# A change to a kernel

A Trainium2 kernel in raw Bass. Each change is traced through the code before it is run; then its result is given, and at the end why.

## The inputs

From the reference program:

~~~python
kernel_name = 'mk_adaln_attn_ffn_d1_seqx_r8_685fd6'
~~~

The reference program's inputs, by name, type and shape:

~~~text
x: float32 [128, 32, 256]
cond_2048: float32 [128, 256]
L0_cond_W_ih: float32 [256, 768]
L0_cond_W_hh: float32 [256, 768]
L0_cond_b_ih: float32 [768]
L0_cond_b_hh: float32 [768]
L0_attn_Wq: float32 [256, 256]
L0_attn_bq: float32 [256]
L0_attn_Wk: float32 [256, 256]
L0_attn_bk: float32 [256]
L0_attn_Wv: float32 [256, 256]
L0_attn_bv: float32 [256]
L0_attn_Wo: float32 [256, 256]
L0_attn_bo: float32 [256]
L0_cond2_coupling: float32 [256, 256]
L0_cond2_bias: float32 [256]
L0_ffn_w_gate: float32 [832, 256]
L0_ffn_w_up: float32 [832, 256]
L0_ffn_w_down: float32 [256, 832]
~~~

## The kernel

This version passes the check below. Parts that the changes do not touch are left out, as marked.

~~~python
import math
from contextlib import ExitStack
import concourse.bass as bass
from concourse import mybir
F32 = mybir.dt.float32
BF16 = mybir.dt.bfloat16
FP16 = mybir.dt.float16
F32R = mybir.dt.float32r
ALU = mybir.AluOpType
ACT = mybir.ActivationFunctionType
X = mybir.AxisListType.X
T = 32
B = 128
NI = 832
NK = 7
DT = 0.01
EPSILON = 0.08
ALPHA = 0.7
BETA = 0.8
CLAMP = 20.0
HALF = 1536.0
MAGIC = 12582912.0 + 0x6600
TINY = 1e-5
def bulk_units():
    first = [("gi", 0, m) for m in range(6)]
    at_step = []
    for t in range(T):
        n, i = divmod(t, 2)
        here = [("gi", n + 1, 3 * i + m) for m in range(3)] if n < 15 else []
        here += [("qk", n - 1, 2 * i + m) for m in range(2)] if n > 0 else []
        at_step.append(here)
    last = [("qk", 15, i) for i in range(4)]
    number = {u: i for i, u in enumerate(first + sum(at_step, []) + last)}
    return first, at_step, last, number
def build(nc, xT, condT, wih, whh, bih, bhh, wq, wk, wv, wo, bqkvo, coupT, cbias, wgT, wuT, wdT, out):
    c = DT / 2
    K1 = EPSILON * c
    A = K1 * BETA
    SH = ALPHA / BETA
    n2 = 1 - A + A * A
    n3 = 1 - 2 * A * n2
    U = 3 / K1
# ... lines 43 to 50 left out
    with ExitStack() as ctx:
        def sb(name, shape, dt=F32):
            return ctx.enter_context(nc.sbuf_tensor(name, shape, dt))
        def sem(name):
            return ctx.enter_context(nc.semaphore(name))
        PS = ctx.enter_context(nc.psum_tensor("PS", [128, 8, 512], F32))
# ... lines 57 to 71 left out
        ones = sb("ones", [128, 128])
        wsum = sb("wsum", [128, 4])
        wmean = sb("wmean", [128, 4])
# ... lines 75 to 77 left out
        kp = lambda d: d.rearrange("(k p) n -> p k n", p=128)
        halves = lambda a: a.rearrange("p (k n) -> p k n", k=2)
        two = lambda a: a.rearrange("p (m n) -> p m n", m=2)
        raw = lambda a: a.bitcast(F32R)
# ... lines 82 to 86 left out
        wo_s = halves(wrk[:, 832:1344])
        coup = halves(h_s[:, 0, 832:1344])
# ... lines 89 to 91 left out
        stages = [k_s[:, 0, 0:1792], k_s[:, 1, 0:1792], h_s[:, 1, 0:1792]]
        w_src = [stages[0][:, 0:2 * NI], stages[1][:, 0:2 * NI], stages[2]]
# ... lines 94 to 103 left out
        PR, PN, PZ = PS[:, 0, 0:256], PS[:, 1, 0:256], PS[:, 2, 0:256]
        cut = lambda at, n: halves(part[:, at:at + n])
        v_hi, v_lo = ([cut(at, 1024), cut(at + 2048, 1024)] for at in (0, 1024))
        wv_hi, wv_lo, wo_hi, wo_lo = cut(5120, 512), cut(5632, 512), cut(8192, 512), cut(8704, 512)
        f_hi, f_lo = ([a] * 7 + [b] for a, b in ((cut(6144, 1024), v_hi[0]), (cut(7168, 1024), v_lo[0])))
        Vs = [big[:, 1024 * r:1024 * (r + 1)].rearrange("p (g n) -> p g n", g=4) for r in range(2)]
        PT = [big[:, 2048 + 512 * r:2560 + 512 * r] for r in range(2)]
        Sc, Sm, Ee, Pn = (big[:, 6144 + 512 * i:6656 + 512 * i].rearrange("p (u n) -> p u n", u=16)
                          for i in range(4))
# ... lines 113 to 123 left out
        def take(n):
            if pos[0] + n > areas[0].shape[1]:
                areas.pop(0)
                pos[0] = 0
            at = pos[0]
            pos[0] += n
            return areas[0][:, at:at + n]
# ... lines 131 to 157 left out
        x1n = [k_s[:, 1, 1792 + 256 * r:2048 + 256 * r] for r in range(2)]
        drive_done = lambda t: 4 * (t // 4) + 4 if t else 2
        by416 = lambda a: a.rearrange("p (s n) -> p s n", s=2)
        q_at = lambda i, a, n=1: sm_[:, 8 * (i % 4) + a:8 * (i % 4) + a + n]
        h_at = lambda i, a, n=1: sm_[:, 32 + 8 * (i % 4) + a:32 + 8 * (i % 4) + a + n]
        wide = lambda a, n: a.broadcast_to([128, n])
        ld_wih = [sem(f"ld_wih{i}") for i in range(3)]
        ld_whh = [sem(f"ld_whh{i}") for i in range(3)]
        ld_x0 = [sem("ld_x0a"), sem("ld_x0b")]
        ld_x = [None] + [sem(f"ld_x{n}") for n in range(1, 8)]
        ld_b, ld_cond, ld_ba, ld_wqk, ld_wv, ld_cb = (
            sem(n) for n in ("ld_b", "ld_cond", "ld_ba", "ld_wqk", "ld_wv", "ld_cb"))
        ld_wo, ld_coup, ld_wd = sem("ld_wo"), sem("ld_coup"), sem("ld_wd")
        ld_w = [sem("ld_wg"), sem("ld_wu")]
        s_const = sem("s_const")
        s_bg, s_wih, s_wqk, s_x1 = sem("s_bg"), sem("s_wih"), sem("s_wqk"), sem("s_x1")
        s_xhi, s_xlo = sem("s_xhi"), sem("s_xlo")
        s_r, s_n, s_z = sem("s_r"), sem("s_n"), sem("s_z")
        s_ar, s_u, s_v, s_az, s_a, s_h = (sem(n) for n in ("s_ar", "s_u", "s_v", "s_az", "s_a", "s_h"))
        s_sr, s_tn, s_sz, s_so = sem("s_sr"), sem("s_tn"), sem("s_sz"), sem("s_so")
        s_hi, s_hb, s_hlo, s_hlo31 = sem("s_hi"), sem("s_hb"), sem("s_hlo"), sem("s_hlo31")
        s_bulk, s_gi, s_qk, s_qka = sem("s_bulk"), sem("s_gi"), sem("s_qk"), sem("s_qka")
        s_wv, s_vs0, s_wo, s_vhi, s_split = (
            sem(n) for n in ("s_wv", "s_vs0", "s_wo", "s_vhi", "s_split"))
        s_pv7 = sem("s_pv7")
        s_S, s_Vp, s_pv, s_o = sem("s_S"), sem("s_Vp"), sem("s_pv"), sem("s_o")
        s_V, s_sc, s_e, s_fhi = sem("s_V"), sem("s_sc"), sem("s_e"), sem("s_fhi")
        s_mx, s_sm, s_sum, s_ri, s_P, s_PT, s_F, s_add = (
            sem(n) for n in ("s_mx", "s_sm", "s_sum", "s_ri", "s_P", "s_PT", "s_F", "s_add"))
        s_wz, s_abs, s_wsum, s_wmean, s_wrec, s_wrnd, s_wtop, s_wq, s_wd = (
            sem(n) for n in ("s_wz", "s_abs", "s_wsum", "s_wmean", "s_wrec", "s_wrnd", "s_wtop", "s_wq", "s_wd"))
# ... lines 189 to 203 left out
        def slot_free(e, u):
            if number[u] >= 5:
                kind, a, b = numbered[number[u] - 5]
                if kind == "gi":
                    e.wait_ge(s_gi, 6 * a + b + 1)
                else:
                    e.wait_ge(s_qk, 4 * a + b + 1)
        bulk_bank = lambda u: PS[:, 3 + number[u] % 5, 0:256]
        def sync(sp):
            xv = xT.rearrange("(k p) t b -> p k t b", p=128)
            x0 = x_s[:, :, 0:512].rearrange("p k (t b) -> p k t b", b=B)
            wcut = lambda a, i: a[:, :, 256 * i:256 * (i + 1)]
            sp.dma_start(wcut(wih_s, 0), wcut(kp(wih), 0)).then_inc(ld_wih[0], 16)
            for k in range(2):
                sp.dma_start(x0[:, k, 0:2], xv[:, k, 0:2, :]).then_inc(ld_x0[0], 16)
            for i in (1, 2):
                sp.dma_start(wcut(wih_s, i), wcut(kp(wih), i)).then_inc(ld_wih[i], 16)
            sp.dma_start(bi[:, :], bih).then_inc(ld_b, 16)
            sp.dma_start(bh[:, :], bhh).then_inc(ld_b, 16)
            sp.dma_start(cond[:, :, :], kp(condT)).then_inc(ld_cond, 16)
            for i in (0, 2):
                sp.dma_start(wcut(whh_s, i), wcut(kp(whh), i)).then_inc(ld_whh[i], 16)
            for k in range(2):
                sp.dma_start(x0[:, k, 2:4], xv[:, k, 2:4, :]).then_inc(ld_x0[1], 16)
            sp.dma_start(wcut(whh_s, 1), wcut(kp(whh), 1)).then_inc(ld_whh[1], 16)
            sp.dma_start(ba[:, :, :], bqkvo).then_inc(ld_ba, 16)
            for i, w in enumerate((wq, wk)):
                sp.dma_start(wqk_s[:, i], kp(w)).then_inc(ld_wqk, 16)
            sp.dma_start(wv_s[:, :, :], kp(wv)).then_inc(ld_wv, 16)
            for n in range(1, 8):
                dst = x_s[:, :, n * 512:(n + 1) * 512].rearrange("p k (t b) -> p k t b", b=B)
                for k in range(2):
                    sp.dma_start(dst[:, k], xv[:, k, 4 * n:4 * n + 4, :]).then_inc(ld_x[n], 16)
            sp.dma_start(cb[:, :], cbias).then_inc(ld_cb, 16)
            sp.wait_ge(s_z, T)
            sp.dma_start(wo_s, kp(wo)).then_inc(ld_wo, 16)
            sp.wait_ge(s_Vp, 8)
            sp.dma_start(coup, kp(coupT)).then_inc(ld_coup, 16)
            for i, w in enumerate((wgT, wuT)):
                sp.dma_start(halves(w_src[i]), kp(w)).then_inc(ld_w[i], 16)
            wdv = stages[2].rearrange("p (k n) -> p k n", k=NK)
            sp.dma_start(wdv[:, 0:6], wdT[0:768, :].rearrange("(k p) n -> p k n", p=128)).then_inc(ld_wd, 16)
            sp.dma_start(wdv[0:64, 6], wdT[768:832, :]).then_inc(ld_wd, 16)
            for i in range(T):
                if i < T - 3:
                    sp.wait_ge(s_out, i + 1)
                else:
                    sp.wait_ge(s_outv, i - T + 4)
                sp.dma_start(out[:, i, :], ob[i % 2]).then_inc(s_st[i % 2], 16)
            sp.wait_ge(s_st[0], 16 * 16)
            sp.wait_ge(s_st[1], 16 * 16)
        def tensor(pe):
            def bulk_unit(u):
                kind, a, b = u
                p = bulk_bank(u)
# ... lines 259 to 284 left out
            def keep_warm(bank, n):
                for i in range(n):
                    pe.matmul(PS[:, bank, 0:128], ones[:, :], ones[:, :], start=True, stop=True)
# ... lines 288 to 318 left out
                                  stop=False)
            pe.wait_ge(s_hlo, T - 1)
            pe.wait_ge(s_hlo31, 1)
            for u in last:
                w, m = divmod(u[2], 2)
                for k in range(2):
                    r = pe.matmul(bulk_bank(u), raw(wqk_hi[:, w, k, m * 128:(m + 1) * 128]), raw(h_lo[1][:, k, :]),
                                  start=False, stop=k == 1)
                r.then_inc(s_bulk, 1)
            def scores(i):
                if i:
                    pe.wait_ge(s_sc, i)
                else:
                    pe.wait_ge(s_qk, 61)
                    pe.wait_ge(s_qka, 3)
                for g in range(4):
                    for kk in range(2):
                        for j in range(4):
                            at = (4 * i + g) * 128 + 32 * j
                            for a in (0, 64):
                                r = pe.matmul(PS[quads[j], a // 64, (2 * g + kk) * 32:(2 * g + kk + 1) * 32],
                                              q_s[a:a + 64, kk, at:at + 32], k_s[a:a + 64, kk, at:at + 32],
                                              start=True, stop=True)
                r.then_inc(s_S, 1)
            def values(i, hf):
                hi, lo = v_hi[i % 2], v_lo[i % 2]
                if (i, hf) == (0, 0):
                    pe.wait_ge(s_wv, 2)
                    pe.wait_ge(s_vs0, 1)
                elif hf == 0:
                    pe.wait_ge(s_split, i)
                if (i, hf) != (0, 0):
                    pe.wait_ge(s_V, 2 * i + hf)
                for g in (2 * hf, 2 * hf + 1):
                    at = slice(g * 128, (g + 1) * 128)
                    passes = [(hi[:, k, at], w[:, k, :]) for w in (wv_lo, wv_hi) for k in range(2)]
                    passes += [(lo[:, k, at], wv_hi[:, k, :]) for k in range(2)]
                    for n, (x, w) in enumerate(passes):
                        if (i, g, n) == (0, 0, 4):
                            pe.wait_ge(s_vs0, 2)
                        r = pe.matmul(PS[:, 2, (g % 2) * 256:(g % 2) * 256 + 256], raw(x), raw(w), start=n == 0,
                                      stop=n == 5)
                r.then_inc(s_Vp, 1)
            def feats_of(i):
                pe.wait_ge(s_V, 2 * i + 2)
                if i == 7:
                    pe.wait_ge(s_sc, 8)
                elif i:
                    pe.wait_ge(s_F, 2 * i)
                pe.wait_ge(s_PT, i + 1)
                for js in ((0, 2), (1, 3)) if i == 7 else ((0, 1, 2, 3),):
                    if js == (1, 3):
                        r.then_inc(s_pv7, 1)
                        pe.wait_ge(s_pv7, 1)
                    for g in range(4):
                        for kk in range(2):
                            for j in js:
                                for a in (0, 64):
                                    hd = 2 * kk + a // 64
                                    r = pe.matmul(feats[i][a:a + 64, j, (4 * kk + g) * T:(4 * kk + g + 1) * T],
                                                  Vs[i % 2][quads[j], g, hd * 64:(hd + 1) * 64],
                                                  PT[i % 2][quads[j], unit(g, hd) * T:(unit(g, hd) + 1) * T],
                                                  start=True, stop=True)
                r.then_inc(s_pv, 1)
            def weight_sum(w):
                pe.wait_ge(s_abs, w + 1)
                pe.matmul(PS[:, 3, w:w + 1], ones[:, :], wsum[:, w:w + 1], start=True, stop=True).then_inc(s_wsum, 1)
            def project(i, m):
                bank, ms = out_bank(i, m), slice(m * 128, (m + 1) * 128)
                if (i, m) == (0, 0):
                    pe.wait_ge(s_wo, 2)
                elif m == 0 and i in (3, 4, 5):
                    pe.wait_ge(s_wmean, i - 2)
                elif (i, m) == (6, 0):
                    pe.wait_ge(s_add, 11)
                elif (i, m) == (6, 1):
                    pe.wait_ge(s_F, 14)
                elif bank == 3:
                    pe.wait_ge(s_add, 2 * i + m)
                elif i == 5:
                    pe.wait_ge(s_sc, 8)
                for k in range(2):
                    pe.wait_ge(s_F, 2 * i + k + 1)
                    passes = [(w[:, k, ms], of_g(x[:, k, :])) for w, x in ((wo_lo, f_hi[i]), (wo_hi, f_lo[i]), (wo_hi, f_hi[i]))]
                    for n, (w, x) in enumerate(passes):
                        r = pe.matmul(PS[:, bank, :], raw(w), raw(x), start=k == 0 and n == 0, stop=k == 1 and n == 2)
                r.then_inc(s_o, 1)
            for i in range(10):
                if i == 0:
                    values(0, 0)
                if i < 8:
                    scores(i)
                if 1 <= i < 8:
                    values(i, 0)
                if i == 8:
                    feats_of(7)
                if i >= 2:
                    if i in (5, 6, 7):
                        pe.wait_ge(s_add, 2 * (i - 2))
                        weight_sum(i - 5)
                    project(i - 2, 0)
                if i < 8:
                    values(i, 1)
                if i >= 2:
                    project(i - 2, 1)
                if 1 <= i < 8:
                    feats_of(i - 1)
            def add(m, w, x):
                return pe.matmul(PS[:, m, 0:128], w, x, start=False, stop=True, skip_group_check=True)
            def coupled(slot, scale=None, x=None):
                for m in range(2):
                    pe.wait_ge(s_seed, 2 * slot + m + 1)
                    pe.wait_ge(s_th, 2 * slot + 1)
                    add(m, coupU[:, 0, m * 128:(m + 1) * 128], cm(th[slot % 2], 0))
                    pe.wait_ge(s_th, 2 * slot + 2)
                    r = add(m, coupU[:, 1, m * 128:(m + 1) * 128], cm(th[slot % 2], 1))
                    if x is not None:
                        r = add(m, scale, cm(x, m))
                    r.then_inc(s_ps, 1)
            pe.wait_ge(s_add, 13)
            keep_warm(3, 9)
            pe.wait_ge(s_cp, 4)
            for t in range(T):
# ... lines 442 to 497 left out
                if t >= 2:
                    i = t - 2
                    if i == 0:
                        pe.wait_ge(s_add, 16)
                    else:
                        pe.wait_ge(s_x1k, i)
# ... lines 504 to 518 left out
            def turn_middle(i):
                pe.wait_ge(s_hqT, i)
                pe.wait_ge(s_hf, i + 1)
                for k in range(NK):
                    r = pe.transpose(ph[:, k * 128:(k + 1) * 128], low(hf[:, k * 128:(k + 1) * 128]), identh[:, :])
                r.then_inc(s_turnh, 1)
            def down(i, to=po):
                pe.wait_ge(s_hqT, i + 1)
                for k in range(NK):
                    r = pe.matmul(to, hqT[:, k, :], wd_q[:, k, :], start=k == 0, stop=k == NK - 1)
                r.then_inc(s_down, 1)
# ... lines 530 to 583 left out
        def scalar(ac):
            def gi_out(u):
                kind, n, m = u
                if n == 0 and m == 0:
                    ac.wait_ge(s_bg, 2)
                ac.wait_ge(s_bulk, number[u] + 1)
                ac.activation(gi[:, n % 2, m, :], bulk_bank(u), ACT.Identity, bias=bg[:, m:m + 1]).then_inc(s_gi, 1)
# ... lines 591 to 594 left out
            for t in range(T):
# ... lines 596 to 608 left out
                ac.wait_ge(s_h, t + 1)
                ac.activation(raw(h_hi[t // 2 % 2][:, :, t % 2 * B:(t % 2 + 1) * B]), hn, ACT.Copy).then_inc(s_hi, 1)
            ac.wait_ge(s_const, 1)
            ac.activation(wsum[:, 3:4], ones[:, 0:1], ACT.Exp)
            ac.wait_ge(s_hb, T)
            ac.activation(raw(v_hi[0]), h_s[:, :, 0:512], ACT.Copy).then_inc(s_vs0, 1)
            for u in (last[0], last[2], last[3]):
                kind, j, i = u
# ... lines 617 to 619 left out
                ac.activation(dst, bulk_bank(u).rearrange("p (t b) -> p t b", t=2), ACT.Identity,
                              bias=ba[:, w, m:m + 1]).then_inc(s_qka, 1)
            def keep_values(i, hf):
                if i >= 2 and hf == 0:
                    ac.wait_ge(s_pv, i - 1)
                ac.wait_ge(s_Vp, 2 * i + hf + 1)
                ac.activation(Vs[i % 2][:, 2 * hf:2 * hf + 2, :].rearrange("p g n -> p (g n)"), PS[:, 2, :],
                              ACT.Copy).then_inc(s_V, 1)
            def keep_scores(i):
                if i:
                    ac.wait_ge(s_sm, i)
                ac.wait_ge(s_S, i + 1)
                ac.activation(Sc.rearrange("p (r u) n -> p r (u n)", r=2), PS[:, 0:2, 0:256], ACT.Copy,
                              scale=0.5).then_inc(s_sc, 1)
            def keep_feats(i):
                if 0 < i < 7:
                    ac.wait_ge(s_o, 2 * i)
                ac.wait_ge(s_pv, i + 1)
                for kk in range(2):
                    ac.activation(raw(f_hi[i][:, kk, :]).rearrange("p (j n) -> p j n", j=4),
                                  feats[i][:, :, kk * 128:(kk + 1) * 128], ACT.Identity,
                                  bias=ba[:, 2, kk:kk + 1]).then_inc(s_fhi, 1)
            def weight_abs(w):
                ac.wait_ge(ld_wd if w == 2 else ld_w[w], 32 if w == 2 else 16)
                if w == 1:
                    ac.wait_ge(s_Vp, 8)
                if w == 2:
                    ac.wait_ge(s_wz, 1)
                    ac.wait_ge(s_Vp, 10)
                ac.activation(w_dst[w], w_src[w], ACT.Abs, accum_out=wsum[:, w:w + 1]).then_inc(s_abs, 1)
            def weight_round(w):
                if w == 0:
                    ac.wait_ge(s_mag, 1)
                ac.wait_ge(s_wrec, w + 1)
                ac.activation(w_src[w], w_src[w], ACT.Identity, scale=wscale[:, w:w + 1],
                              bias=mag[:, 0:1]).then_inc(s_wrnd, 1)
            for i in range(9):
                if i == 8:
                    keep_feats(7)
                if i < 8:
                    if i == 0:
                        keep_values(0, 0)
                    keep_scores(i)
                    if i:
                        keep_values(i, 0)
                    if i in (5, 6):
                        weight_round(i - 5)
                    if i:
                        ac.wait_ge(s_P, i)
                    ac.wait_ge(s_sm, i + 1)
                    ac.activation(Ee, Sm, ACT.Exp).then_inc(s_e, 1)
                    if 4 <= i < 7:
                        weight_abs(i - 4)
                    keep_values(i, 1)
                    if i == 0:
                        ac.wait_ge(ld_wo, 16)
                        ac.activation(raw(wo_hi), wo_s, ACT.Copy).then_inc(s_wo, 1)
                if 1 <= i < 8:
                    keep_feats(i - 1)
            def drive_block(n, k, a=0, b=512):
                ac.activation(drive[:, n % 2, k, a:b], x_s[:, k, n * 512 + a:n * 512 + b], ACT.Identity,
                              bias=cb[:, k:k + 1], scale=U).then_inc(s_dr, 1)
            def integers(i):
                if i == 0:
                    ac.wait_ge(s_mag, 2)
                ac.wait_ge(s_s1, i + 1)
                ac.activation(qf, pq, ACT.Identity, scale=q_at(i, 4), bias=mag[:, 0:1]).then_inc(s_qf, 1)
            def stage(slot):
                s = slot % 4
                src = qn[slot // 4 % 2] if s == 0 else qs[s - 1]
                for m in range(2):
                    if slot == 0:
# ... lines 692 to 694 left out
                    else:
                        ac.wait_ge(s_next, 2 * slot - 1 + m)
                    ac.activation(cm(th[slot % 2], m), cm(src, m), ACT.Tanh).then_inc(s_th, 1)
                if slot == 0:
                    ac.wait_ge(s_F, 16)
                ac.activation(sqP, src, ACT.Square, scale=math.sqrt(cube[s])).then_inc(s_sq, 1)
            for t in range(T):
                stage(4 * t)
                if t == 0:
                    weight_round(2)
                    ac.wait_ge(s_cb, 1)
                    ac.wait_ge(s_add, 16)
                    for k in range(2):
                        drive_block(0, k, 0, 128)
                    for k in range(2):
                        drive_block(0, k, 128, 512)
                if t >= 3:
                    i = t - 3
                    ac.wait_ge(s_s2, i + 1)
                    ac.activation(hf[:, 0:NI], hN[i % 2], ACT.Identity, scale=h_at(i, 4), bias=mag[:, 0:1]).then_inc(s_hf, 1)
                stage(4 * t + 1)
                if t >= 3:
                    ac.wait_ge(s_turnh, t - 2)
                    ac.activation(hqT, ph.rearrange("p (k n) -> p k n", k=NK), ACT.Copy, bias=-HALF).then_inc(s_hqT, 1)
                if t:
                    integers(t - 1)
                stage(4 * t + 2)
                if t >= 1:
                    ac.wait_ge(s_turnqi, t)
                    ac.activation(qiT, pqi.rearrange("p (k n) -> p k n", k=2), ACT.Copy, bias=-HALF).then_inc(s_qiT, 1)
                if t >= 3:
                    i = t - 3
# ... lines 727 to 729 left out
                    ac.wait_ge(s_down, i + 1)
                    ac.activation(x1n[i % 2], px, ACT.Copy).then_inc(s_x1k, 1)
                    if i >= 2:
                        ac.wait_ge(s_st[i % 2], 16 * (i // 2))
                    ac.activation(ob[i % 2], po, ACT.Copy, scale=h_at(i, 2)).then_inc(s_osc, 1)
                n, j = t // 4 + 1, t % 4
                if n < 8:
# ... lines 737 to 741 left out
                if t >= 1:
# ... lines 743 to 745 left out
                    ac.activation(by416(sg), pg, ACT.Silu, scale=q_at(i, 2)).then_inc(s_sg, 1)
            def middle(i, a=0, b=NI):
                ac.wait_ge(s_s2, i + 1)
                ac.activation(hf[:, a:b], hN[i % 2][:, a:b], ACT.Identity, scale=h_at(i, 4),
                              bias=mag[:, 0:1]).then_inc(s_hf, 1)
            def middle_turned(i):
                ac.wait_ge(s_down, i)
                ac.wait_ge(s_turnh, i + 1)
                ac.activation(hqT, ph.rearrange("p (k n) -> p k n", k=NK), ACT.Copy, bias=-HALF).then_inc(s_hqT, 1)
            middle(T - 3)
            ac.wait_ge(s_s1, T)
            ac.activation(qf, pq, ACT.Identity, scale=q_at(T - 1, 4), bias=mag[:, 0:1]).then_inc(s_qf, 1)
            ac.wait_ge(s_turnqi, T)
            ac.activation(qiT, pqi.rearrange("p (k n) -> p k n", k=2), ACT.Copy, bias=-HALF).then_inc(s_qiT, 1)
            middle_turned(T - 3)
            ac.wait_ge(s_hN, 2 * (T - 1))
# ... lines 762 to 775 left out
        def vector(ve):
# ... lines 777 to 789 left out
            def qk_out(u):
                kind, j, i = u
                w, m = divmod(i, 2)
                dst = (q_s, k_s)[w][:, m, :].rearrange("p (b t) -> p t b", t=T)[:, 2 * j:2 * j + 2, :]
                if j == 0 and i == 0:
                    ve.wait_ge(ld_ba, 16)
                ve.wait_ge(s_bulk, number[u] + 1)
                ve.tensor_scalar(dst, bulk_bank(u).rearrange("p (t b) -> p t b", t=2), ba[:, w, m:m + 1], None,
                                 ALU.add).then_inc(s_qk, 1)
            for t in range(T):
# ... lines 800 to 804 left out
                if t == 1:
                    ve.wait_ge(ld_wqk, 32)
                    ve.tensor_copy(raw(wqk_hi), wqk_s).then_inc(s_wqk, 1)
                if t in (2, 3):
                    ve.wait_ge(s_wqk, t - 1)
                    ve.tensor_tensor(raw(wqk_lo[:, t - 2]), wqk_s[:, t - 2], wqk_hi[:, t - 2],
                                     ALU.subtract).then_inc(s_wqk, 1)
                if t == T - 2:
                    ve.wait_ge(ld_wv, 16)
                    ve.wait_ge(s_bulk, number["gi", 15, 5] + 1)
                    ve.tensor_copy(raw(wv_hi), wv_s[:, :, :]).then_inc(s_wv, 1)
                if t == T - 1:
                    ve.wait_ge(s_wv, 1)
                    ve.tensor_tensor(raw(wv_lo), wv_s[:, :, :], wv_hi, ALU.subtract).then_inc(s_wv, 1)
                ve.wait_ge(s_gi, 6 * (n + 1))
                ve.wait_ge(s_r, t + 1)
# ... lines 821 to 833 left out
                ve.wait_ge(s_so, t + 1)
                ve.tensor_tensor(g_u, g_u, g_o, ALU.mult).then_inc(s_a, 1)
                if t >= 2:
                    ve.wait_ge(s_hlo, t - 1)
# ... lines 838 to 842 left out
                else:
                    hi, lo = (a[1][:, :, B:2 * B] for a in (h_hi, h_lo))
                    qk_out(qks[0])
                    ve.wait_ge(s_hi, T)
                    ve.tensor_tensor(raw(lo), hn, hi, ALU.subtract).then_inc(s_hlo31, 1)
                    qk_out(qks[1])
                if n < 14:
                    if col == 0 and n % 2 == 0:
                        ve.wait_ge(ld_x[(n + 2) // 2], 32)
                    at = (n + 2) * 256 + col
                    ve.tensor_copy(raw(x_hi[n % 2][:, :, col:col + B]), x_s[:, :, at:at + B]).then_inc(s_xhi, 1)
            ve.wait_ge(s_vs0, 1)
            ve.tensor_tensor(raw(v_lo[0]), h_s[:, :, 0:512], v_hi[0], ALU.subtract).then_inc(s_vs0, 1)
            qk_out(last[1])
            def maximum(i):
                ve.wait_ge(s_sc, i + 1)
                ve.tensor_reduce(mx, Sc, X, ALU.max).then_inc(s_mx, 1)
                if i:
                    ve.wait_ge(s_e, i)
                ve.wait_ge(s_mx, i + 1)
                ve.tensor_tensor(Sm, Sc, bc(mx), ALU.subtract).then_inc(s_sm, 1)
            def normal(i):
                ve.wait_ge(s_e, i + 1)
                ve.tensor_reduce(sm, Ee, X, ALU.add).then_inc(s_sum, 1)
                ve.wait_ge(s_sum, i + 1)
                ve.reciprocal(ri, sm).then_inc(s_ri, 1)
                ve.wait_ge(s_ri, i + 1)
                ve.tensor_tensor(Pn, Ee, bc(ri), ALU.mult).then_inc(s_P, 1)
            def turn(i):
                if i >= 2:
                    ve.wait_ge(s_pv, i - 1)
                ve.wait_ge(s_P, i + 1)
                ve.transpose(PT[i % 2], Pn.rearrange("p u n -> p (u n)")).then_inc(s_PT, 1)
            def keep_feats(i):
                by_j = lambda a: a.rearrange("p (j n) -> p j n", j=4)
                ve.wait_ge(s_fhi, 2 * i + 2)
                for kk in range(2):
                    ve.scalar_tensor_tensor(by_j(raw(f_lo[i][:, kk, :])), feats[i][:, :, kk * 128:(kk + 1) * 128],
                                            ba[:, 2, kk:kk + 1], by_j(f_hi[i][:, kk, :]), ALU.add,
                                            ALU.subtract).then_inc(s_F, 1)
            def residual(i, m):
                xd = x_s[:, m, :].rearrange("p (t b) -> p t b", b=B)[:, :, 16 * i:16 * i + 16]
                ve.wait_ge(s_o, 2 * i + m + 1)
                ve.scalar_tensor_tensor(xd, PS[:, out_bank(i, m), :].rearrange("p (b t) -> p t b", t=T),
                                        ba[:, 3, m:m + 1], xd, ALU.add, ALU.add).then_inc(s_add, 1)
            def weight_mean(w):
                ve.wait_ge(s_wsum, w + 1)
                ve.tensor_scalar(wmean[:, w:w + 1], PS[:, 3, w:w + 1], 1.0 / (NI * 256), TINY, ALU.mult,
                                 ALU.max).then_inc(s_wmean, 1)
            def weight_scale(w):
                ve.wait_ge(s_wmean, w + 1)
                ve.reciprocal(wscale[:, w:w + 1], wmean[:, w:w + 1]).then_inc(s_wrec, 1)
            def weight_top(w, half):
                n = (NK * 128 if w == 2 else NI)
                at = slice(half * n, (half + 1) * n)
                ve.wait_ge(s_wrnd, w + 1)
                ve.tensor_scalar(w_dst[w][:, at], w_src[w][:, at], MAGIC, 1.0, ALU.subtract, ALU.min).then_inc(s_wtop, 1)
            def weight_quant(w):
                ve.wait_ge(s_wtop, 2 * w + 2)
                ve.tensor_scalar(w_dst[w], w_dst[w], -1.0, None, ALU.max).then_inc(s_wd if w == 2 else s_wq, 1)
            def start_values():
                condf = flat(cond[:, :, :])
                ve.wait_ge(s_split, 7)
                ve.wait_ge(s_S, 8)
                ve.tensor_copy(qn[0], condf)
                ve.tensor_scalar(pn[0], condf, SH, U, ALU.subtract, ALU.mult).then_inc(s_q0, 1)
                ve.wait_ge(ld_cb, 16)
                ve.tensor_scalar(cb[:, :], cb[:, :], SH, U, ALU.subtract, ALU.mult).then_inc(s_cb, 1)
                ve.memset(hf[:, NI:NK * 128], MAGIC).then_inc(s_mag, 1)
                ve.memset(wvec, 1.0 / 127.0).then_inc(s_wvec, 1)
                ve.wait_ge(s_wvec, 1)
                ve.tensor_scalar(wvec[:, 1:3], wmean[:, 0:2], 1.0 / 127.0, None, ALU.mult).then_inc(s_wvec, 1)
                ve.tensor_scalar(wvec[:, 4:5], wmean[:, 2:3], 1.0 / 127.0, None, ALU.mult).then_inc(s_wvec, 1)
            for i in range(8):
                if i >= 5:
                    weight_mean(i - 5)
                    weight_scale(i - 5)
                maximum(i)
                if i == 1:
                    ve.wait_ge(s_wo, 1)
                    ve.tensor_tensor(raw(wo_lo), wo_s, wo_hi, ALU.subtract).then_inc(s_wo, 1)
                if 2 <= i < 7:
                    residual(i - 2, 0)
                if i == 7:
                    weight_top(0, 0)
                normal(i)
                if 2 <= i < 7:
                    residual(i - 2, 1)
                turn(i)
                if i >= 1:
                    keep_feats(i - 1)
                if i == 3:
                    ve.wait_ge(s_Vp, 8)
                    ve.memset(stages[2][64:128, 1536:1792], 0.0).then_inc(s_wz, 1)
            residual(5, 0)
            residual(5, 1)
            start_values()
            keep_feats(7)
            residual(6, 0)
            residual(6, 1)
            def seed_1(t):
                if t:
                    ve.wait_ge(s_p, t)
                else:
                    ve.wait_ge(s_add, 16)
                ve.wait_ge(s_dr, drive_done(t))
                for m in range(2):
                    if t:
                        ve.wait_ge(s_next, 8 * t - 1 + m)
                    ve.tensor_tensor(PS[:, m, 0:128], I_at(t)[:, m], cm(pn[t % 2], m), ALU.subtract).then_inc(s_seed, 1)
            def seed_2(t, m):
                ve.wait_ge(s_next, 8 * t + 1 + m)
                ve.scalar_tensor_tensor(PS[:, m, 0:128], cm(pn[t % 2], m), -(1 - A), I_at(t)[:, m], ALU.mult,
                                        ALU.add).then_inc(s_seed, 1)
            def seed_3(t, m):
                ve.wait_ge(s_W3, t + 1)
                ve.wait_ge(s_next, 8 * t + 3 + m)
                ve.scalar_tensor_tensor(PS[:, m, 0:128], cm(qn[t % 2], m), (1 + 2 * A * kap) / (2 * c4), cm(W3, m),
                                        ALU.mult, ALU.add).then_inc(s_seed, 1)
            def seed_4(t):
                ve.wait_ge(s_dq, t + 1)
                ve.wait_ge(s_WZ, t + 1)
                for m in range(2):
                    ve.wait_ge(s_next, 8 * t + 5 + m)
                    ve.scalar_tensor_tensor(PS[:, m, 0:128], cm(dq, m), 1 / c4, cm(WZ, m), ALU.mult,
                                            ALU.add).then_inc(s_seed, 1)
            def cubic(slot, src):
                s = slot % 4
                ve.wait_ge(s_sq, slot + 1)
                ve.scalar_tensor_tensor(w_, sqP, cube[s] * own[s], src, ALU.subtract, ALU.mult).then_inc(s_w, 1)
            def nexts(slot, dst):
                ve.wait_ge(s_w, slot + 1)
                for m in range(2):
                    ve.wait_ge(s_ps, 2 * slot + m + 1)
                    ve.scalar_tensor_tensor(dst(m), PS[:, m, 0:128], of_ps[slot % 4], cm(w_, m), ALU.mult,
                                            ALU.subtract).then_inc(s_next, 1)
# ... lines 979 to 983 left out
            for t in range(T):
                q = qn[t % 2]
                def product(i, g):
                    at = slice(g * 416, (g + 1) * 416)
                    ve.scalar_tensor_tensor(hN[i % 2][:, at], pg[:, g], q_at(i, 3), sg[:, at], ALU.mult,
                                            ALU.mult).then_inc(s_hN, 1)
                seed_1(t)
                if t < 2:
# ... lines 992 to 1000 left out
                if t >= 1:
                    i = t - 1
                    ve.wait_ge(s_turnq, i + 1)
                    ve.tensor_reduce(q_at(i, 0), pq, X, ALU.max, apply_absolute_value=True).then_inc(s_red, 1)
                nexts(4 * t, lambda m: cm(qs[0], m))
                seed_2(t, 0)
                if t < T - 1:
                    ve.wait_ge(s_t1, t + 1)
                    ve.wait_ge(s_next, 8 * t + 2)
                    ve.scalar_tensor_tensor(t2, t1, horner[1], qs[0], ALU.mult, ALU.add).then_inc(s_t2, 1)
                if t >= 1:
                    ve.wait_ge(s_red, t)
                    if t == 1:
                        ve.wait_ge(s_wvec, 3)
                    ve.scalar_tensor_tensor(q_at(i, 1, 3), wide(q_at(i, 0), 3), TINY, wvec[:, 0:3], ALU.max,
                                            ALU.mult).then_inc(s_tq, 1)
                seed_2(t, 1)
                if t >= 1:
# ... lines 1019 to 1030 left out
                if t >= 2:
                    i = t - 2
                    ve.wait_ge(s_hN, 2 * i + 2)
                    ve.tensor_reduce(h_at(i, 0), hN[i % 2], X, ALU.max, apply_absolute_value=True).then_inc(s_mxh, 1)
                cubic(4 * t + 2, qs[1])
                nexts(4 * t + 2, lambda m: cm(qs[2], m))
# ... lines 1037 to 1041 left out
                if t < T - 1:
                    ve.wait_ge(s_t2, t + 1)
                    ve.wait_ge(s_next, 8 * t + 4)
                    ve.scalar_tensor_tensor(t3, t2, horner[2], qs[1], ALU.mult, ALU.add).then_inc(s_t3, 1)
                cubic(4 * t + 3, qs[2])
                if t < T - 1:
                    ve.wait_ge(s_t3, t + 1)
                    ve.wait_ge(s_next, 8 * t + 6)
                    ve.scalar_tensor_tensor(t4, t3, horner[3], qs[2], ALU.mult, ALU.add).then_inc(s_t4, 1)
                if t >= 2:
                    ve.wait_ge(s_thh, i + 1)
# ... lines 1053 to 1058 left out
            def middle_scale(i):
                ve.wait_ge(s_hN, 2 * i + 2)
                ve.tensor_reduce(h_at(i, 0), hN[i % 2], X, ALU.max, apply_absolute_value=True).then_inc(s_mxh, 1)
                ve.wait_ge(s_mxh, i + 1)
                ve.scalar_tensor_tensor(h_at(i, 1, 2), wide(h_at(i, 0), 2), TINY, wvec[:, 3:5], ALU.max,
                                        ALU.mult).then_inc(s_thh, 1)
                ve.wait_ge(s_thh, i + 1)
                ve.reciprocal(h_at(i, 4), h_at(i, 1)).then_inc(s_s2, 1)
            def put_out(i, down, x1):
                ve.wait_ge(s_down, i + 1)
                ve.wait_ge(s_st[i % 2], 16 * (i // 2))
                ve.scalar_tensor_tensor(ob[i % 2], down, h_at(i, 2), x1, ALU.mult, ALU.add).then_inc(s_outv, 1)
            i = T - 1
            ve.wait_ge(s_turnq, T)
            ve.tensor_reduce(q_at(i, 0), pq, X, ALU.max, apply_absolute_value=True).then_inc(s_red, 1)
            ve.wait_ge(s_red, T)
            ve.scalar_tensor_tensor(q_at(i, 1, 3), wide(q_at(i, 0), 3), TINY, wvec[:, 0:3], ALU.max,
                                    ALU.mult).then_inc(s_tq, 1)
            ve.wait_ge(s_tq, T)
            ve.reciprocal(q_at(i, 4), q_at(i, 1)).then_inc(s_s1, 1)
# ... lines 1079 to 1106 left out
        def gpsimd(po_):
            po_.memset(ones[:, :], 1.0).then_inc(s_const, 1)
            po_.memset(ident[:, :], 0.0).then_inc(s_const, 1)
            po_.wait_ge(s_const, 2)
# ... lines 1111 to 1114 left out
            for t in range(T):
# ... lines 1116 to 1120 left out
                if t < T - 1:
                    po_.wait_ge(s_hi, t + 1)
                    po_.tensor_tensor(raw(lo), hn, hi, ALU.subtract).then_inc(s_hlo, 1)
                if n < 14:
                    at = (n + 2) * 256 + col
# ... lines 1126 to 1131 left out
            for i in range(9):
                if i < 7:
                    src, hi, lo = h_s[:, :, (i + 1) * 512:(i + 2) * 512], v_hi[(i + 1) % 2], v_lo[(i + 1) % 2]
                    if i:
                        po_.wait_ge(s_Vp, 2 * i)
                        po_.wait_ge(s_P, i)
                    po_.tensor_copy(raw(hi), src).then_inc(s_vhi, 1)
                    if i == 0:
                        po_.wait_ge(s_bulk, number[last[-1]] + 1)
                    po_.wait_ge(s_vhi, i + 1)
                    po_.tensor_tensor(raw(lo), src, hi, ALU.subtract).then_inc(s_split, 1)
                if i == 8:
                    po_.wait_ge(ld_coup, 16)
                    po_.wait_ge(s_Vp, 16)
                    po_.wait_ge(s_P, 8)
                    po_.tensor_scalar(coupU, coup, U, 0.0, ALU.mult, ALU.add).then_inc(s_cp, 1)
                    for dst, f in ((id_q1, (1 - kap) / c4), (id_s2, -kap / c4), (id_z3, (2 - 2 * kap) / c4)):
                        po_.tensor_scalar(dst, ident[:, :], f, 0.0, ALU.mult, ALU.add).then_inc(s_cp, 1)
            for t in range(T):
                p, q = pn[t % 2], qn[t % 2]
                if t:
                    po_.wait_ge(s_p, t)
                else:
                    po_.wait_ge(s_q0, 1)
                if t < T - 1:
                    po_.tensor_scalar(v1, p, horner[0], 0.0, ALU.mult, ALU.add).then_inc(s_v1, 1)
                if t:
                    po_.wait_ge(s_seed, 8 * t + 2)
                po_.tensor_scalar(uz, p, -n3, 0.0, ALU.mult, ALU.add).then_inc(s_uz, 1)
                po_.tensor_scalar(u3, p, -n2, 0.0, ALU.mult, ALU.add).then_inc(s_u3, 1)
                if t < T - 1:
                    if t:
# ... lines 1164 to 1198 left out
def kernel(x, cond_2048, L0_cond_W_ih, L0_cond_W_hh, L0_cond_b_ih, L0_cond_b_hh, L0_attn_Wq, L0_attn_bq,
# ... lines 1200 to 1205 left out
    def cols(b):
        return np.asarray(b).reshape(-1, 128).T
# ... lines 1208 to 1220 left out
    args = [nc.dram_tensor(k, v.shape, mb.dt.from_np(v.dtype), kind="ExternalInput").ap() for k, v in arrays.items()]
    out = nc.dram_tensor("out", (128, 32, 256), mb.dt.float32, kind="ExternalOutput").ap()
# ... lines 1223 to 1226 left out
~~~

## The check

Each version is built for the chip and then run in the instruction-level simulator with its race detector on. The run must end, and the outputs must be finite and agree with the reference within bounds. A version can fail by a data race, a semaphore race, a deadlock, NaN or inf, wrong values, a read of memory that it has not written, or a refusal by the build. The simulator fills memory that was never written with NaN and refuses most reads of bytes that still belong to an earlier tile.

## Change 1, to the kernel above

~~~diff
--- before.py
+++ after.py
@@ -167,8 +167,8 @@
         ld_x = [None] + [sem(f"ld_x{n}") for n in range(1, 8)]
         ld_b, ld_cond, ld_ba, ld_wqk, ld_wv, ld_cb = (
             sem(n) for n in ("ld_b", "ld_cond", "ld_ba", "ld_wqk", "ld_wv", "ld_cb"))
-        ld_wo, ld_coup, ld_wd = sem("ld_wo"), sem("ld_coup"), sem("ld_wd")
-        ld_w = [sem("ld_wg"), sem("ld_wu")]
+        ld_wo = sem("ld_wo")
+        ld_p = [sem("ld_p0"), sem("ld_p1")]
         s_const = sem("s_const")
         s_bg, s_wih, s_wqk, s_x1 = sem("s_bg"), sem("s_wih"), sem("s_wqk"), sem("s_x1")
         s_xhi, s_xlo = sem("s_xhi"), sem("s_xlo")
@@ -237,13 +237,19 @@
             sp.dma_start(cb[:, :], cbias).then_inc(ld_cb, 16)
             sp.wait_ge(s_z, T)
             sp.dma_start(wo_s, kp(wo)).then_inc(ld_wo, 16)
-            sp.wait_ge(s_Vp, 8)
-            sp.dma_start(coup, kp(coupT)).then_inc(ld_coup, 16)
-            for i, w in enumerate((wgT, wuT)):
-                sp.dma_start(halves(w_src[i]), kp(w)).then_inc(ld_w[i], 16)
             wdv = stages[2].rearrange("p (k n) -> p k n", k=NK)
-            sp.dma_start(wdv[:, 0:6], wdT[0:768, :].rearrange("(k p) n -> p k n", p=128)).then_inc(ld_wd, 16)
-            sp.dma_start(wdv[0:64, 6], wdT[768:832, :]).then_inc(ld_wd, 16)
+            wds = wdT[0:768, :].rearrange("(k p) n -> p k n", p=128)
+            pieces = [(halves(w_src[i])[:, k, at], kp(w)[:, k, at]) for i, w in enumerate((wgT, wuT)) for k in range(2)
+                      for at in (slice(0, 416), slice(416, NI))]
+            pieces += [(wdv[:, 2 * n:2 * n + 2], wds[:, 2 * n:2 * n + 2]) for n in range(3)]
+            pieces += [(wdv[0:64, 6], wdT[768:832, :]), (coup, kp(coupT))]
+            sp.wait_ge(s_S, 4)
+            for n, (dst, src) in enumerate(pieces):
+                if n == 8:
+                    sp.wait_ge(s_Vp, 8)
+                if n >= 2:
+                    sp.wait_ge(ld_p[n % 2], 16 * (n // 2))
+                sp.dma_start(dst, src).then_inc(ld_p[n % 2], 16)
             for i in range(T):
                 if i < T - 3:
                     sp.wait_ge(s_out, i + 1)
@@ -328,6 +334,8 @@
             def scores(i):
                 if i:
                     pe.wait_ge(s_sc, i)
+                    if i >= 6:
+                        pe.wait_ge(s_wmean, i - 5)
                 else:
                     pe.wait_ge(s_qk, 61)
                     pe.wait_ge(s_qka, 3)
@@ -362,7 +370,7 @@
             def feats_of(i):
                 pe.wait_ge(s_V, 2 * i + 2)
                 if i == 7:
-                    pe.wait_ge(s_sc, 8)
+                    pe.wait_ge(s_wmean, 3)
                 elif i:
                     pe.wait_ge(s_F, 2 * i)
                 pe.wait_ge(s_PT, i + 1)
@@ -381,14 +389,13 @@
                                                   start=True, stop=True)
                 r.then_inc(s_pv, 1)
             def weight_sum(w):
+                pe.wait_ge(s_sc, w + 6)
                 pe.wait_ge(s_abs, w + 1)
-                pe.matmul(PS[:, 3, w:w + 1], ones[:, :], wsum[:, w:w + 1], start=True, stop=True).then_inc(s_wsum, 1)
+                pe.matmul(PS[:, 1, 256 + w:257 + w], ones[:, :], wsum[:, w:w + 1], start=True, stop=True).then_inc(s_wsum, 1)
             def project(i, m):
                 bank, ms = out_bank(i, m), slice(m * 128, (m + 1) * 128)
                 if (i, m) == (0, 0):
                     pe.wait_ge(s_wo, 2)
-                elif m == 0 and i in (3, 4, 5):
-                    pe.wait_ge(s_wmean, i - 2)
                 elif (i, m) == (6, 0):
                     pe.wait_ge(s_add, 11)
                 elif (i, m) == (6, 1):
@@ -410,19 +417,16 @@
                     scores(i)
                 if 1 <= i < 8:
                     values(i, 0)
-                if i == 8:
-                    feats_of(7)
                 if i >= 2:
-                    if i in (5, 6, 7):
-                        pe.wait_ge(s_add, 2 * (i - 2))
-                        weight_sum(i - 5)
                     project(i - 2, 0)
+                if i in (5, 6, 7):
+                    weight_sum(i - 5)
+                if 1 <= i < 9:
+                    feats_of(i - 1)
                 if i < 8:
                     values(i, 1)
                 if i >= 2:
                     project(i - 2, 1)
-                if 1 <= i < 8:
-                    feats_of(i - 1)
             def add(m, w, x):
                 return pe.matmul(PS[:, m, 0:128], w, x, start=False, stop=True, skip_group_check=True)
             def coupled(slot, scale=None, x=None):
@@ -640,7 +644,8 @@
                                   feats[i][:, :, kk * 128:(kk + 1) * 128], ACT.Identity,
                                   bias=ba[:, 2, kk:kk + 1]).then_inc(s_fhi, 1)
             def weight_abs(w):
-                ac.wait_ge(ld_wd if w == 2 else ld_w[w], 32 if w == 2 else 16)
+                for p in ld_p:
+                    ac.wait_ge(p, 32 * (w + 1))
                 if w == 1:
                     ac.wait_ge(s_Vp, 8)
                 if w == 2:
@@ -653,29 +658,26 @@
                 ac.wait_ge(s_wrec, w + 1)
                 ac.activation(w_src[w], w_src[w], ACT.Identity, scale=wscale[:, w:w + 1],
                               bias=mag[:, 0:1]).then_inc(s_wrnd, 1)
-            for i in range(9):
-                if i == 8:
-                    keep_feats(7)
-                if i < 8:
-                    if i == 0:
-                        keep_values(0, 0)
-                    keep_scores(i)
-                    if i:
-                        keep_values(i, 0)
-                    if i in (5, 6):
-                        weight_round(i - 5)
-                    if i:
-                        ac.wait_ge(s_P, i)
-                    ac.wait_ge(s_sm, i + 1)
-                    ac.activation(Ee, Sm, ACT.Exp).then_inc(s_e, 1)
-                    if 4 <= i < 7:
-                        weight_abs(i - 4)
-                    keep_values(i, 1)
-                    if i == 0:
-                        ac.wait_ge(ld_wo, 16)
-                        ac.activation(raw(wo_hi), wo_s, ACT.Copy).then_inc(s_wo, 1)
-                if 1 <= i < 8:
+            for i in range(8):
+                if i == 0:
+                    keep_values(0, 0)
+                keep_scores(i)
+                if i:
+                    keep_values(i, 0)
+                    ac.wait_ge(s_P, i)
+                ac.wait_ge(s_sm, i + 1)
+                ac.activation(Ee, Sm, ACT.Exp).then_inc(s_e, 1)
+                if 4 <= i < 7:
+                    weight_abs(i - 4)
+                if i:
                     keep_feats(i - 1)
+                keep_values(i, 1)
+                if i == 0:
+                    ac.wait_ge(ld_wo, 16)
+                    ac.activation(raw(wo_hi), wo_s, ACT.Copy).then_inc(s_wo, 1)
+                if i in (5, 6):
+                    weight_round(i - 5)
+            keep_feats(7)
             def drive_block(n, k, a=0, b=512):
                 ac.activation(drive[:, n % 2, k, a:b], x_s[:, k, n * 512 + a:n * 512 + b], ACT.Identity,
                               bias=cb[:, k:k + 1], scale=U).then_inc(s_dr, 1)
@@ -887,7 +889,7 @@
                                         ba[:, 3, m:m + 1], xd, ALU.add, ALU.add).then_inc(s_add, 1)
             def weight_mean(w):
                 ve.wait_ge(s_wsum, w + 1)
-                ve.tensor_scalar(wmean[:, w:w + 1], PS[:, 3, w:w + 1], 1.0 / (NI * 256), TINY, ALU.mult,
+                ve.tensor_scalar(wmean[:, w:w + 1], PS[:, 1, 256 + w:257 + w], 1.0 / (NI * 256), TINY, ALU.mult,
                                  ALU.max).then_inc(s_wmean, 1)
             def weight_scale(w):
                 ve.wait_ge(s_wmean, w + 1)
@@ -914,31 +916,29 @@
                 ve.tensor_scalar(wvec[:, 1:3], wmean[:, 0:2], 1.0 / 127.0, None, ALU.mult).then_inc(s_wvec, 1)
                 ve.tensor_scalar(wvec[:, 4:5], wmean[:, 2:3], 1.0 / 127.0, None, ALU.mult).then_inc(s_wvec, 1)
             for i in range(8):
-                if i >= 5:
-                    weight_mean(i - 5)
-                    weight_scale(i - 5)
+                if i >= 3:
+                    residual(i - 3, 1)
                 maximum(i)
                 if i == 1:
                     ve.wait_ge(s_wo, 1)
                     ve.tensor_tensor(raw(wo_lo), wo_s, wo_hi, ALU.subtract).then_inc(s_wo, 1)
-                if 2 <= i < 7:
+                if i >= 2:
                     residual(i - 2, 0)
-                if i == 7:
-                    weight_top(0, 0)
                 normal(i)
-                if 2 <= i < 7:
-                    residual(i - 2, 1)
+                if i >= 5:
+                    weight_mean(i - 5)
+                    weight_scale(i - 5)
                 turn(i)
                 if i >= 1:
                     keep_feats(i - 1)
                 if i == 3:
                     ve.wait_ge(s_Vp, 8)
                     ve.memset(stages[2][64:128, 1536:1792], 0.0).then_inc(s_wz, 1)
-            residual(5, 0)
             residual(5, 1)
+            weight_top(0, 0)
             start_values()
+            residual(6, 0)
             keep_feats(7)
-            residual(6, 0)
             residual(6, 1)
             def seed_1(t):
                 if t:
@@ -1141,7 +1141,7 @@
                     po_.wait_ge(s_vhi, i + 1)
                     po_.tensor_tensor(raw(lo), src, hi, ALU.subtract).then_inc(s_split, 1)
                 if i == 8:
-                    po_.wait_ge(ld_coup, 16)
+                    po_.wait_ge(ld_p[0], 112)
                     po_.wait_ge(s_Vp, 16)
                     po_.wait_ge(s_P, 8)
                     po_.tensor_scalar(coupU, coup, U, 0.0, ALU.mult, ALU.add).then_inc(s_cp, 1)
~~~

### Trace

1. The diff, hunk by hunk.
 - Semaphores: `ld_coup`, `ld_wd`, `ld_w` go; `ld_p[0..1]` come.
 - sync: 13 pieces after `s_S` >= 4: 0-7 the gate and up weights into `stages[0]`, `stages[1]`, 8-10 `wdv` pairs, 11 the `wdv[0:64, 6]` tail, 12 `coup`.
 - tensor: `scores(i>=6)` waits `s_wmean`; `feats_of(7)` waits `s_wmean` 3; `weight_sum` writes bank 1 columns 256+w after `s_sc` w+6; `project` loses a wait; the order per trip changes.
 - scalar: `weight_abs` waits both `ld_p`; its loop is reordered.
 - vector: `weight_mean` reads bank 1; loop and tail are reordered.
 - gpsimd: waits `ld_p[0]` >= 112.

2. Load counts. Piece n goes to `ld_p[n % 2]`. Even pieces 0,2,4,6,8,10,12 make 7*16 = 112; odd pieces 1,3,5,7,9,11 make 96. Before piece n the queue waits `ld_p[n%2] >= 16*(n//2)`, that is, every earlier piece on that semaphore. So one DMA per semaphore is in flight, and partial counts cannot be confused, which is the hazard the Trainium skill names on its DMA page. `weight_abs(w)` waits 32(w+1) on both: w=0 needs pieces 0-3 (gate, k 0 and 1, two halves each), w=1 pieces 4-7, w=2 pieces 8-11. `ld_p[1]` ends at 96, met. Gpsimd's 112 includes piece 12, `coup`. The names `ld_coup`, `ld_wd`, `ld_w` have no printed reader left; whether a left-out line uses one cannot be seen.

3. Are the destinations free at the earlier load? `stages[0]` is `k_s[:, 0, 0:1792]` and `stages[1]` is `k_s[:, 1, 0:1792]`. `scores(i)` reads `k_s[a, kk, at:at+32]` with at = (4i+g)*128+32j, so block i covers columns 512i to 512i+511. Columns 0:1664 are read by blocks 0-3 (block 3 ends at 2047). `sp.wait_ge(s_S, 4)` comes after `scores(3)` completes, so both halves of `k_s` columns 0:1664 are dead. `s_S` rises on the last matmul, and the Trainium skill's TensorE page says matmuls complete in program order. Writers of `k_s` ended before scores began (`s_qk` 61, `s_qka` 3).
 `stages[2]` is `h_s[:, 1, 0:1792]`. Gpsimd's split reads `h_s` columns 512(i+1)..; columns up to 1791 involve splits i = 0,1,2 (512-2047). Piece 8 waits `s_Vp` 8, which follows `values(3,1)`; `values(3,0)` waited `s_split` 3. So split i=2, the last reader below 2048, is done. `coup` is `h_s[:, 0, 832:1344]`, same cover. The memset of `stages[2][64:128, 1536:1792]` waits `s_Vp` 8 too and is disjoint from piece 11's partitions 0:64; pieces 8-10 cover six blocks of 256 = 0:1536.

4. `w_dst` is left out. `weight_abs` keeps `s_Vp` 8 for w=1 and 10 for w=2, and w=0 had only the load wait before; formerly the gate load itself followed `s_Vp` 8. Now w=0 runs in ac trip 4, after `keep_values(4,0)`, which waits `s_Vp` >= 9. So that guarantee survives, on the same engine, in program order. In trip 4 the abs comes before `keep_feats(3)`, as before.

5. PE order per trip i: scores(i), values(i,0), project(i-2,0), weight_sum(i-5), feats_of(i-1), values(i,1), project(i-2,1). Does it deadlock? Trip 1: `feats_of(0)` needs `s_V` 2 = `keep_values(0,1)`, in ac trip 0; it also needs `s_PT` 1 (ve trip 0). `values(1,1)` needs `s_V` 3, keep_values(1,0), in ac trip 1 before keep_feats(0). Ac trip 1: keep_scores(1), keep_values(1,0), s_P 1, s_sm 2, exp, keep_feats(0) needs `s_pv` 1, then keep_values(1,1) needs `s_Vp` 4 from values(1,1). PE feats_of(0) precedes values(1,1). Consistent.
 Trip 2: project(0,0) needs `s_F` 1,2: ve trip 1 keep_feats(0) after turn(1). Turn(1) needs `s_P` 2, from `s_e` 2, ac trip 1's exp, before anything of trip 2. Then feats_of(1) needs `s_F` 2 and `s_PT` 2. Fine. Ve trip 2: maximum(2) needs `s_sc` 3, residual(0,0) needs `s_o` 1, normal(2) needs `s_e` 3, turn(2) needs `s_pv` 1, keep_feats(1) needs `s_fhi` 4. Ac's keep_feats(1) waits `s_o` 2, = project(0,1), issued on PE at the end of trip 2 after values(2,1).

6. Does that `s_o` wait close a cycle? Ac trip 2: keep_feats(1) waits `s_o` >= 2 (`0 < i < 7`) before keep_values(2,1). PE trip 2: values(2,1) waits `s_V` >= 2*2+1 = 5, which is keep_values(2,0), already earlier in ac trip 2. Then project(0,1) waits `s_F` 2 and, if bank 3, `s_add` 2*0+1 = 1, from residual(0,0) in ve trip 2. That residual needs only `s_o` 1. So project(0,1) issues without needing keep_values(2,1). Ac then proceeds. General i: keep_feats(i-1) waits `s_o` 2(i-1), project(i-2,1), with values(i,1) needing `s_V` 2i+1 only. Closed.
 project(i,0) at trip i+2 with bank 3 waits `s_add` 2i: residual(i-1,1), now at ve trip (i-1)+3 = i+2, first in the trip. It needs `s_o` 2i, end of PE trip i+1. Fine. Its order in `s_add`: residual(0,0), trip 3: (0,1), (1,0), trip 4: (1,1), (2,0)... ends trip 7: (4,1),(5,0), then (5,1),(6,0),(6,1). Monotone: (i,m) is number 2i+m+1.

7. Last trips. project(5,0) in trip 7: `out_bank` is left out; it waits either `s_add` 10 (residual(4,1), ve trip 7 start, needs `s_o` 10 from PE trip 6) or `s_sc` 8. `s_sc` 8 is keep_scores(7), which needs `s_S` 8 and `s_sm` 7. scores(7) now waits `s_sc` 7 and `s_wmean` 2. `s_wmean` 2 is weight_mean(1), ve trip 6 after normal(6), needing `s_wsum` 2: weight_sum(1), PE trip 6, needing `s_sc` 7 and `s_abs` 2 (ac trip 5). Normal(6) needs `s_e` 7, ac trip 6. No loop. `scores(6)` needs `s_wmean` 1: ve trip 5 after normal(5); weight_sum(0) in PE trip 5 needs `s_sc` 6, `s_abs` 1 (ac trip 4). Fine. weight_sum(2) in trip 7 needs `s_sc` 8, `s_abs` 3: ac trip 6, weight_abs(2), with `s_wz` (ve trip 3), `s_Vp` 10 and the loads. Good; it precedes keep_feats(5) there.
 weight_round(0) in ac trip 5 ends needs `s_wrec` 1 (ve trip 5), and also `s_mag` 1. Who raises `s_mag`? weight_round waits `s_mag` >= 1 for w=0; start_values raises one with the hf memset after the loop, and `integers` wants 2. The first must be on a left-out line, since the earlier version also rounded in trip 5, before start_values; that position was the same loop trip.

8. Round against abs: weight_round(0) needs `s_wrec` 1 in ve trip 5; weight_mean(0) follows `maximum(5)`, normal(5), which need only exp(5). It now sits after keep_values(5,1), needing `s_Vp` 12 = values(5,1), PE trip 5, after feats_of(4). feats_of(4) needs `s_F` 8 (ve trip 4) and `s_PT` 5. Closed.

9. Bank 1 sharing. weight_sum writes `PS[:, 1, 256+w]` after `s_sc` w+6, so ScalarE's read of scores w+5 in banks 0:2 is done. The next scores write waits `s_wmean`, after VectorE's read. feats_of(7) waits `s_wmean` 3. Scores matmuls and feats themselves are TensorE, queue ordered; but `scores` matmuls use row tiles at a=0 and 64 into banks 0 and 1, and weight_sum follows `s_sc`, so those finished. Does any other tensor use bank 1 meanwhile? `feats[i]` and `out_bank` are left out. If feats or out_bank for i in 4..6 lay in bank 1, scores would already clash with them; the pre-existing `s_sc, 8` waits in project(5) and feats_of(7) imply that banks 0/1 serve project(5) and feats[7]. project(5,0) in trip 7, then, after `s_sc` 8, weight_sum(2) into bank 1.

10. So: project(5,m) sits in banks 0 or 1? `elif i == 5: pe.wait_ge(s_sc, 8)` applies to whichever m is not bank 3. Formerly m=0 of i=5 waited `s_wmean` 3 because weight_sum(2) wrote bank 3, which suggests project(i,0) uses bank 3 for i = 3,4,5, while project(5,1) took `s_sc` 8, a score bank. In the new order project(5,1) follows weight_sum(2), feats_of(7-1), values(7,1). If its bank is 1, VectorE's read of weight_sum(2) (weight_mean(2), ve trip 7) must precede. project(5,1) waits `s_F` 12, keep_feats(5), `ve` trip 6, which does not cover weight_mean(2). Does anything between? feats_of(6) waits `s_PT` 7, trip 6. values(7,1) waits `s_V` 15, ac keep_values(7,0). None covers ve trip 7's weight_mean. But feats_of(7) formerly waited `s_sc` 8 and ran before project(6,0), after project(5,1) in trip 7: feats[7] spans a whole bank (4*256 columns of F32 = two banks if `[128, 4, 256]`), so feats[7] uses two banks. With js split (0,2),(1,3) around `s_pv7`, a j of one pair shares a bank with a j of the other: two banks. project(5,1) is read by residual(5,1), and old feats_of(7) waited no `s_add` 12, so out_bank(5,1) is not in the banks of feats[7]. If feats[7] takes banks 0 and 1, is project(5,1) elsewhere? Then the `s_sc` 8 wait would be for nothing. Scores use `PS[quads[j], a // 64, ...]`, banks 0 and 1 only.

11. Resolving: feats[7] could span one score bank and another. feats at T*8 = 256 columns per j, 4 j = 1024 fp32 = 2 banks. project(5,1) therefore holds one score bank and feats[7] the other plus one more, or the feats[7] wait on `s_sc` covers just one. The new wait in `feats_of(7)` on `s_wmean` 3 replaces `s_sc` 8, which marks feats[7] as the one in bank 1, so project(5,1) would be in bank 0. The alternative would need bank 1 for project(5,1) and bank 0 for feats[7], where `s_wmean` 3 would be needless. Bank 0 is consistent, though unseen.

12. feats_of(7) in trip 8 runs after project(6,0), which waits `s_add` 11 (residual(5,0), ve trip 7, needs `s_o` 11). Fine. project(6,1) waits `s_F` 14. project(7,0) needs `s_F` 16, keep_feats(7) after residual(6,0), which needs `s_o` 13, PE trip 8. If project(6,0) shares a feats[7] bank, project(6,0) now precedes feats_of(7) and residual(6,0) still has to read it; formerly it followed feats[7]. Its wait `s_add` 11 names the bank of project(5,0), bank 3, away from feats[7]. Project(6,1) on `s_F` 14 is the bank of feats[6].
 start_values now follows weight_top(0,0) (`s_wrnd` 1, ac trip 5), `qn[0]` guards unchanged. ac's keep_feats(7) has no `s_o` wait, as before; f_hi[7] reuses v_hi[0], last read by values(6), done.

13. Weighing. Counts of `ld_p`, order of the engines and the early `k_s` overwrite all close on printed lines. The riskiest new access is `weight_sum` into bank 1, closed by `s_sc` w+6 before and `s_wmean` after; the residue is project(5,1) against weight_mean(2), where the left-out `out_bank` decides and the waits point to bank 0. The forecast is a pass, with a bank race as the main alternative.

Verdict before the run: it passes the check (chance of passing: 70 in 100).

### Result

The version passed the check. It also gave the right result on a Trainium2 chip.

## Why change 1 passed

A near version failed with a semaphore race:

~~~text
SemaphoreRace: SP (I-12376) waits for semaphore $124 ld_wg >= 16, which can be met by SP (I-12373) (incremented it to 16) and also by SP (I-12374) (incremented it to 32): on hardware the wait may pass after either.
~~~

From that version to this one:

~~~diff
--- before.py
+++ after.py
@@ -168,6 +168,6 @@
         ld_b, ld_cond, ld_ba, ld_wqk, ld_wv, ld_cb = (
             sem(n) for n in ("ld_b", "ld_cond", "ld_ba", "ld_wqk", "ld_wv", "ld_cb"))
-        ld_wo, ld_coup, ld_wd = sem("ld_wo"), sem("ld_coup"), sem("ld_wd")
-        ld_w = [sem("ld_wg"), sem("ld_wu")]
+        ld_wo = sem("ld_wo")
+        ld_p = [sem("ld_p0"), sem("ld_p1")]
         s_const = sem("s_const")
         s_bg, s_wih, s_wqk, s_x1 = sem("s_bg"), sem("s_wih"), sem("s_wqk"), sem("s_x1")
@@ -238,26 +238,17 @@
             sp.wait_ge(s_z, T)
             sp.dma_start(wo_s, kp(wo)).then_inc(ld_wo, 16)
-            sp.wait_ge(s_S, 4)
-            for i, w in enumerate((wgT, wuT)):
-                for n in range(4):
-                    k, at = n // 2, slice(n % 2 * 416, n % 2 * 416 + 416)
-                    if n >= 2:
-                        sp.wait_ge(ld_w[i], 16 * (n - 1))
-                    elif i:
-                        sp.wait_ge(ld_w[0], 16 * (n + 3))
-                    sp.dma_start(halves(w_src[i])[:, k, at], kp(w)[:, k, at]).then_inc(ld_w[i], 16)
-            sp.wait_ge(s_Vp, 8)
             wdv = stages[2].rearrange("p (k n) -> p k n", k=NK)
             wds = wdT[0:768, :].rearrange("(k p) n -> p k n", p=128)
-            for n in range(3):
-                if n < 2:
-                    sp.wait_ge(ld_w[1], 16 * (n + 3))
-                else:
-                    sp.wait_ge(ld_wd, 16)
-                sp.dma_start(wdv[:, 2 * n:2 * n + 2], wds[:, 2 * n:2 * n + 2]).then_inc(ld_wd, 16)
-            sp.wait_ge(ld_wd, 32)
-            sp.dma_start(wdv[0:64, 6], wdT[768:832, :]).then_inc(ld_wd, 16)
-            sp.wait_ge(ld_wd, 48)
-            sp.dma_start(coup, kp(coupT)).then_inc(ld_coup, 16)
+            pieces = [(halves(w_src[i])[:, k, at], kp(w)[:, k, at]) for i, w in enumerate((wgT, wuT)) for k in range(2)
+                      for at in (slice(0, 416), slice(416, NI))]
+            pieces += [(wdv[:, 2 * n:2 * n + 2], wds[:, 2 * n:2 * n + 2]) for n in range(3)]
+            pieces += [(wdv[0:64, 6], wdT[768:832, :]), (coup, kp(coupT))]
+            sp.wait_ge(s_S, 4)
+            for n, (dst, src) in enumerate(pieces):
+                if n == 8:
+                    sp.wait_ge(s_Vp, 8)
+                if n >= 2:
+                    sp.wait_ge(ld_p[n % 2], 16 * (n // 2))
+                sp.dma_start(dst, src).then_inc(ld_p[n % 2], 16)
             for i in range(T):
                 if i < T - 3:
@@ -654,5 +645,6 @@
                                   bias=ba[:, 2, kk:kk + 1]).then_inc(s_fhi, 1)
             def weight_abs(w):
-                ac.wait_ge(ld_wd if w == 2 else ld_w[w], 64)
+                for p in ld_p:
+                    ac.wait_ge(p, 32 * (w + 1))
                 if w == 1:
                     ac.wait_ge(s_Vp, 8)
@@ -1150,5 +1142,5 @@
                     po_.tensor_tensor(raw(lo), src, hi, ALU.subtract).then_inc(s_split, 1)
                 if i == 8:
-                    po_.wait_ge(ld_coup, 16)
+                    po_.wait_ge(ld_p[0], 112)
                     po_.wait_ge(s_Vp, 16)
                     po_.wait_ge(s_P, 8)
~~~

The likeliest place to break was the chain of 13 piece loads on shared semaphores. In the near version two loads were in flight on one semaphore: for `ld_w[0]`, pieces n = 0 and 1 were issued with no wait between, then `sp.wait_ge(ld_w[i], 16 * (n - 1))` asked for 16 at n = 2. Either load could supply it, and that is what the message says: `ld_wg >= 16` can be met by I-12373 or I-12374.

Here `.then_inc(ld_p[n % 2], 16)` alternates the semaphores, and `sp.wait_ge(ld_p[n % 2], 16 * (n // 2))` before piece n >= 2 waits for all n // 2 earlier loads on the same one. Piece 2 waits `ld_p[0]` at 16, raised only by piece 0; piece 12 waits 96, raised by pieces 0, 2, 4, 6, 8, 10. At most one load per semaphore is outstanding, two in all.

The readers fit: `ac.wait_ge(p, 32 * (w + 1))` on both semaphores covers pieces 0-3, 0-7 and 0-11, and `po_.wait_ge(ld_p[0], 112)` covers seven even pieces, `coup` last. The rule comes from the message; the Trainium skill's DMA page supports it: one semaphore per in-flight slot.

The trace in hindsight. The forecast was right. Step 2 decided it: it recounted 112 and 96 and showed one load per semaphore in flight.

Step 6 gives the printed order of `s_add` correctly; residual(7,m) is not in the printed vector lines, so `s_add` 16 rests on left-out lines.

Step 9 is false where it says that feats or `out_bank` in bank 1 for i in 4..6 "would already clash" with scores: project(5,m), project(6,m) and feats_of(6) are issued after scores(7), the last one, so no later scores write could clash with them.

Steps 9 to 12 infer banks from waits, since `out_bank` and `feats` are left out; the placement of project(5,1) in bank 0 is a guess. The pass settles for the simulator that no bank race was reported there. Step 4 rests on unseen `w_dst`, and step 7 on an unseen `s_mag` increment. The chip run gave the right result too, though it does not prove every order.

To carry over. When one large DMA is cut into pieces that share semaphores, count for each wait which pieces in flight could supply its value; alternate semaphores and wait for the earlier piece before issuing the next on the same one.
